# A change to a kernel

A Trainium2 kernel in raw Bass. Each change is traced through the code before it is run; then its result is given, and at the end why.

## The inputs

From the reference program:

~~~python
kernel_name = 'mk_seq_preln_d1_jaxref_r8_bb622b'
_drawn_inputs = setup_inputs
def setup_inputs(seed: int=0):
    np.random.seed(seed)
    _w = jnp.asarray
    def _L0_attn_setup():
        import jax, jax.numpy as jnp
        import numpy as np
        B, S, D, H = (4, 256, 128, 16)
        HD = D // H
        LN_EPS = 1e-05
        KERN_EPS = 1e-06
        def kernel_func(q, k):
            scores = jnp.einsum('bhqd,bhkd->bhqk', q, k) / jnp.sqrt(jnp.asarray(HD, q.dtype))
            w = jax.nn.relu(scores)
            return w / (jnp.sum(w, axis=-1, keepdims=True) + KERN_EPS)
        key = jax.random.key(seed)
        k1, k2, k3 = jax.random.split(key, 3)
        scale = 1.0 / np.sqrt(D)
        return {'x': jax.random.normal(k1, (B, S, D), dtype=jnp.float32), 'w_qkv': jax.random.normal(k2, (D, 3 * D), dtype=jnp.float32) * scale, 'w_out': jax.random.normal(k3, (D, D), dtype=jnp.float32) * scale, 'b_out': jnp.zeros((D,), dtype=jnp.float32), 'gamma': jnp.ones((D,), dtype=jnp.float32), 'beta': jnp.zeros((D,), dtype=jnp.float32)}
    _L0_attn_in = _L0_attn_setup()
    def _L0_ffn_setup():
        import jax, jax.numpy as jnp
        import numpy as np
        INPUT_SIZE = 128
        OUTPUT_SIZE = 128
        key = jax.random.key(seed)
        kx, kt, kp, ktn, kpn = jax.random.split(key, 5)
        x = jax.random.normal(kx, (8, 256, INPUT_SIZE), dtype=jnp.float32)
        theta = jax.random.normal(kt, (INPUT_SIZE, OUTPUT_SIZE), dtype=jnp.float32) * 0.02
        phi = jax.random.normal(kp, (INPUT_SIZE, OUTPUT_SIZE), dtype=jnp.float32) * 0.02
        theta_noise = jax.random.normal(ktn, (INPUT_SIZE, OUTPUT_SIZE), dtype=jnp.float32) * 0.01
        phi_noise = jax.random.normal(kpn, (INPUT_SIZE, OUTPUT_SIZE), dtype=jnp.float32) * 0.01
        return {'x': x, 'theta': theta, 'phi': phi, 'theta_noise': theta_noise, 'phi_noise': phi_noise}
    _L0_ffn_in = _L0_ffn_setup()
    _d = {'L0_attn_x': _L0_attn_in['x'], 'L0_attn_w_qkv': _L0_attn_in['w_qkv'], 'L0_attn_w_out': _L0_attn_in['w_out'], 'L0_attn_b_out': _L0_attn_in['b_out'], 'L0_attn_gamma': _L0_attn_in['gamma'], 'L0_attn_beta': _L0_attn_in['beta'], 'L0_ffn_theta': _L0_ffn_in['theta'], 'L0_ffn_phi': _L0_ffn_in['phi'], 'L0_ffn_theta_noise': _L0_ffn_in['theta_noise'], 'L0_ffn_phi_noise': _L0_ffn_in['phi_noise']}
    _x0 = _d['L0_attn_x']
    _d['L0_attn_x'] = jax.random.normal(jax.random.fold_in(jax.random.key(seed), 1), (1, 2048, 128), dtype=_x0.dtype)
    del _x0
    return _d
def setup_inputs(seed=0):
    import zlib
    import numpy as np
    out = dict(_drawn_inputs(seed))
    spreads = {'L0_attn_b_out': (0.0, 0.1), 'L0_attn_gamma': (1.0, 0.2), 'L0_attn_beta': (0.0, 0.1)}
    factors = {'L0_ffn_theta': 8.0, 'L0_ffn_theta_noise': 8.0}
    for name, (base, spread) in spreads.items():
        noise = np.random.default_rng([zlib.crc32(name.encode()), seed]).standard_normal(out[name].shape)
        drawn = base * np.exp(spread * noise) if base else spread * noise
        out[name] = jnp.asarray(drawn.astype(out[name].dtype))
    for name, factor in factors.items():
        out[name] = (out[name] * factor).astype(out[name].dtype)
    return out
~~~

## The kernel

This version passes the check below. Parts that the changes do not touch are left out, as marked.

~~~python
import math
from contextlib import ExitStack
import concourse.bass as bass
from concourse import mybir
F32 = mybir.dt.float32
F32R = mybir.dt.float32r
ALU = mybir.AluOpType
ACT = mybir.ActivationFunctionType
P = 128
S, D, H = 2048, 128, 16
HD = D // H
NT = S // P
TPC = 4
NC = NT // TPC
CW = TPC * P
G = 4
HPG = H // G
VW = 32
STEPS = G * NT
W_STEPS = 4
WARM_UP = 7
PSUM_PAIRS = 3
LAG = 2
FIRST_BOTH_LATE = ((4, 11, 13, 15), (3, 8, 10, 12, 14), (3, 5, 10, 12), (5, 8, 13))
DVE_BOTH_LATE = ((), (), (7,), (11,))
BOTH_LATE = ((3, 7, 11, 13, 15), (3, 5, 6, 8, 9, 11, 15), (3, 7, 11, 15), (3, 7, 11, 15))
LN_EPS = 1e-5
DEN_EPS = 1e-6 * math.sqrt(HD)
TWO_PI = 2 * math.pi
ROUND = 1.5 * 2.0**23
TWO_PI_PARTS = (6.28125, 0.0019340515136718750, TWO_PI - 6.28125 - 0.0019340515136718750)
PI_BELOW = 3.1415925
NORM_SEQ = 2
POST_SEQ = 7
class Own:
    def __init__(self, engine, sem, base=0):
        self.engine, self.sem, self.base, self.n = engine, sem, base, 0
    def later(self, instruction):
        self.n += 1
        instruction.then_inc(self.sem, 1)
    def wait(self):
        self.engine.wait_ge(self.sem, self.base + self.n)
    def __call__(self, instruction):
        self.later(instruction)
        self.wait()
def block_kernel(nc, x, w_qkv, w_out, b_out, gamma, beta, theta, phi, theta_noise, phi_noise, out):
    x_v = x.rearrange("o (p t) d -> p (o t) d", p=P)
    out_v = out.rearrange("o (p t) d -> p (o t) d", p=P)
    ctx = ExitStack()
    with ctx:
        def sb(name, shape, dt=F32):
            return ctx.enter_context(nc.sbuf_tensor(name, shape, dt))
        def sem(name):
            return ctx.enter_context(nc.semaphore(name))
        ident = sb("ident", [P, P])
        x_sb = sb("x_sb", [P, NT, D])
        xn = sb("xn", [P, NT, D])
        xT = sb("xT", [P, NT * P])
        wqkv_sb = sb("wqkv_sb", [P, 3 * D])
        w3 = sb("w3", [P, 3, D])
        w_rep = sb("w_rep", [P, 2, P])
        k_head = sb("k_head", [P, CW], F32R)
        q_head = sb("q_head", [P, CW], F32R)
        low_rows = sb("low_rows", [P, 2])
        wout_sb = sb("wout_sb", [P, D])
        bout_b = sb("bout_b", [P, D])
        gamma_b = sb("gamma_b", [P, D])
        beta_b = sb("beta_b", [P, D])
        k_hi = sb("k_hi", [P, S], F32R)
        k_lo = sb("k_lo", [P, S], F32R)
        q_hi = sb("q_hi", [P, S], F32R)
        q_lo = sb("q_lo", [P, S], F32R)
        k_rep = sb("k_rep", [P, G, S], F32R)
        q_rep = sb("q_rep", [P, G, CW], F32R)
        v_sb = sb("v_sb", [P, NT, H, VW])
        w_buf = sb("w_buf", [P, W_STEPS, HPG, CW])
        pv_sb = sb("pv_sb", [P, CW])
# ... lines 78 to 82 left out
        pv_dram = nc.dram_tensor("pv_dram", [G, HPG, VW, CW], F32).ap()
        inverse_dram = nc.dram_tensor("inverse_dram", [H, CW], F32).ap()
# ... lines 85 to 110 left out
        eps_dram = nc.dram_tensor("eps_dram", [NT, P], F32).ap()
# ... lines 112 to 117 left out
        sc = [ctx.enter_context(nc.psum_tensor(f"sc{i}", [P, 2, CW], F32)) for i in range(PSUM_PAIRS)]
        pv = [ctx.enter_context(nc.psum_tensor(f"pv{i}", [P, CW], F32)) for i in range(2)]
        xT_bank = [sc[0], pv[1][:, :], pv[1][:, :], pv[1][:, :]]
        k_bank = [pv[1][:, :], pv[0][:, :], pv[1][:, :], pv[1][:, :]]
        v_bank = [sc[2][:, 0, :], pv[1][:, :], pv[1][:, :], pv[1][:, :]]
        q_bank = [pv[1][:, :], pv[0][:, :], pv[1][:, :], pv[0][:, :]]
        x_loaded = [sem(f"x_loaded{c}") for c in range(NC)]
# ... lines 125 to 134 left out
        rep_done = sem("rep_done")
        k_head_ready = sem("k_head_ready")
        q_head_ready = sem("q_head_ready")
        rep_ready = sem("rep_ready")
# ... lines 139 to 216 left out
        def k_turn(c):
            return (4, 1, 2, 3)[c]
        def chunk(c):
            return bass.ds(c * TPC, TPC)
        class Part:
            def __init__(self, j, half=None):
                self.j, self.half = j, half
                self.n = j if half is None else j + half
                self.lo, self.tiles = (0, TPC) if half is None else (2 * half, 2)
                self.own = (post_own[half or 0], POST_SEQ * (0 if half else j))
                if half is None:
                    self.o_bank = self.y_bank = pv[1]
                    self.x1_bank = pv[0]
                else:
                    self.pv_bank, self.o_bank = sc[half][:, 0, :], sc[half][:, 1, :]
                    self.y_bank = sc[2][:, half, :]
                    self.x1_bank = self.pv_bank
            def sl(self):
                return slice(self.lo, self.lo + self.tiles)
            def cols(self):
                return slice(self.lo * P, (self.lo + self.tiles) * P)
            def all(self):
                return range(self.lo, self.lo + self.tiles)
            def rows(self):
                return bass.ds(self.j * TPC + self.lo, self.tiles)
            def pieces(self):
                if self.half is None:
                    return [(2 * self.j + i, range(2 * i, 2 * i + 2), pv[1]) for i in range(2)]
                return [(2 * (self.j + self.half) + i, range(self.lo + i, self.lo + i + 1), bank)
                        for i, bank in enumerate((self.o_bank, self.y_bank))]
        def pair_bank(c, s, late):
            return (2 * (STEPS * c + s) + late) % PSUM_PAIRS
        def act_takes_both(c, s):
            return s % NT in (BOTH_LATE if c else FIRST_BOTH_LATE)[s // NT]
        def dve_takes_both(c, s):
            return c == 0 and s % NT in DVE_BOTH_LATE[s // NT]
        def row(v, d):
            return v[:, :].unsqueeze(1).to_broadcast([P, d, D])
        with nc.Block() as block:
            @block.sync
            def _(sp):
                def replicate_q(c, g):
                    for j in range(4):
                        src = q_lo if j % 2 else q_hi
                        sp.dma_start(
                            q_rep[j:P:4, g, :].bitcast(F32),
                            src[32 * g:32 * g + 32, bass.ds(c * CW, CW)].bitcast(F32),
                        ).then_inc(q_loaded[g], 16)
                def replicate_k(g, lo, n, done, parts=range(4)):
                    for j in parts:
                        src = k_lo if j // 2 else k_hi
                        sp.dma_start(
                            k_rep[j:P:4, g, lo:lo + n].bitcast(F32),
                            src[32 * g:32 * g + 32, lo:lo + n].bitcast(F32),
                        ).then_inc(done, 16)
                def store(part):
                    sp.wait_ge(x2_ready, part.n + 1 if part.half is None else part.j + 2 * part.half + 2)
                    sp.dma_start(out_v[:, part.rows(), :], x2[:, part.sl(), :]).then_inc(stored, 16)
                def save_values(c, g):
                    m = G * c + g
                    sp.wait_ge(pv_out, m + 1)
                    if g == 0 and c > 0:
                        sp.wait_ge(raw_loaded, 16 * c)
                        sp.wait_ge(sums_loaded, 16 * c)
                    sp.dma_start(pv_dram[g].rearrange("i v q -> (i v) q"), pv_sb[:, :]).then_inc(pv_saved, 16)
# ... lines 282 to 296 left out
                def next_queries(c, g):
                    if c == 0:
                        sp.wait_ge(q_lo_ready, c + 2)
                    for s in scores:
                        sp.wait_ge(s, STEPS * c + NT * (g + 1))
                    replicate_q(c + 1, g)
# ... lines 303 to 345 left out
            def _(pool):
# ... lines 347 to 354 left out
                def pad_v(g):
                    heads = slice(HPG * g, HPG * (g + 1))
                    nc.gpsimd.memset(v_sb[:, :, heads, HD + 1:VW], 0.0).then_inc(v_pad, 1)
                pad_v(0)
                def means(c):
                    return mv[:, chunk(c), 0:1].to_broadcast([P, TPC, D])
                def normalise_x(c):
                    pool.wait_ge(rstd_ready, c + 1)
                    nc.gpsimd.tensor_tensor(xn[:, chunk(c), :], x_sb[:, chunk(c), :],
                                            means(c), ALU.subtract).then_inc(centred, 1)
                    pool.wait_ge(centred, c + 1)
                    nc.gpsimd.tensor_tensor(xn[:, chunk(c), :], xn[:, chunk(c), :],
                                            rstd[:, chunk(c)].unsqueeze(2).to_broadcast([P, TPC, D]),
                                            ALU.mult).then_inc(xn_ready, 1)
# ... lines 369 to 394 left out
                def scale_o(c, groups):
                    rows = slice(0, HPG * HD * groups)
                    pool.wait_ge(raw_loaded, 16 * (c + 1))
                    pool.wait_ge(scale_loaded, 16 * (c + 1))
                    if c > 0:
                        pool.wait_ge(proj_done, c)
                    nc.gpsimd.tensor_tensor(oT[rows, :], o_raw[rows, :], o_scale[rows, :],
                                            ALU.mult).then_inc(oT_ready if groups == G else oT_three, 1)
                def mean_again(part):
                    pool.wait_ge(x1_ready, part.n + 1)
                    nc.gpsimd.tensor_tensor(x2[:, part.sl(), :], x1[:, part.sl(), :],
                                            mv[:, part.rows(), 0:1].to_broadcast([P, part.tiles, D]),
                                            ALU.add).then_inc(mean_back, 1)
                def finish(part):
                    mean_again(part)
                    for n, tiles, _ in part.pieces():
                        sl = slice(tiles.start, tiles.stop)
                        pool.wait_ge(sq_ready, n + 1)
                        nc.gpsimd.tensor_tensor(mag[:, sl, :], sq[:, sl, 0, :], sq[:, sl, 1, :],
                                                ALU.add).then_inc(sum_ready, 1)
                    pool.wait_ge(mag_ready, 2 * part.n + 2)
                    pool.wait_ge(mean_back, part.n + 1)
                    nc.gpsimd.tensor_tensor(x2[:, :, :], x2[:, :, :], mag[:, :, :], ALU.add).then_inc(x2_ready, 1)
# ... lines 418 to 428 left out
                    nc.gpsimd.tensor_tensor(x_tail[:, 0, :, :], xn[:, last, :], row(bias_tail, TPC),
                                            ALU.add).then_inc(x_tail_centred, 1)
                    pool.wait_ge(x_tail_centred, 1)
                    nc.gpsimd.tensor_tensor(x_tail[:, 1, :, :], x_tail[:, 0, :, :], row(gamma_b, TPC),
                                            ALU.mult).then_inc(tail_ready, 1)
                nc.gpsimd.memset(eps_col[:, :], LN_EPS).then_inc(eps_ready, 1)
                scale_o(0, G)
                finish(Part(0))
                centred_tail()
                for c in range(1, NC - 1):
                    scale_o(c, G)
                    pool.wait_ge(x2_ready, c)
                    pool.wait_ge(stored, 16 * c)
                    finish(Part(c))
                scale_o(NC - 1, G - 1)
                pool.wait_ge(x2_ready, NC - 1)
                pool.wait_ge(stored, 16 * (NC - 1))
                for half in range(2):
                    mean_again(Part(NC - 1, half))
            @block.scalar
            def _(act):
                def root(c):
                    act.wait_ge(var_ready, c + 1)
                    nc.scalar.activation(rstd[:, chunk(c)], inv_var[:, chunk(c)], ACT.Sqrt).then_inc(rstd_ready, 1)
                def take_xT(c):
                    act.wait_ge(xT_done, c + 2)
                    nc.scalar.copy(xT[:, c * CW:(c + 1) * CW], xT_bank[c]).then_inc(xT_ready, 1)
                def take_k(c):
                    act.wait_ge(k_done, k_turn(c))
                    nc.scalar.copy(k_hi[:, c * CW:(c + 1) * CW], k_bank[c]).then_inc(k_hi_ready, 1)
                def take_q(c):
                    act.wait_ge(q_done, c + 1)
                    nc.scalar.copy(q_hi[:, c * CW:(c + 1) * CW], q_bank[c]).then_inc(q_hi_ready, 1)
                def take_v(c):
                    act.wait_ge(v_done, c + 1)
                    act.wait_ge(var_ready, c + 1)
                    nc.scalar.activation(v_sb[:, chunk(c), :, HD],
                                         inv_var[:, chunk(c)].unsqueeze(2).to_broadcast([P, TPC, H]), ACT.Sqrt)
                    for t in range(TPC):
                        n = c * TPC + t
                        last = nc.scalar.activation(v_sb[:, n, :, 0:HD],
                                                    v_bank[c][:, t * P:(t + 1) * P].rearrange("p (h d) -> p h d", h=H),
                                                    ACT.Copy, scale=inv_var[:, n:n + 1])
                    last.then_inc(v_ready, 1)
                def take_head(head, bank, n, ready, cols):
                    act.wait_ge(rep_done, n + 1)
                    nc.scalar.copy(head[:, cols], bank[:, cols]).then_inc(ready, 1)
                act.dma_start(x_sb[:, 2:TPC, :], x_v[:, 2:TPC, :]).then_inc(x_second, 16)
                act.wait_ge(ident_ready, 1)
                nc.scalar.activation(spare_act[:, :], ident[:, 0:1], ACT.Sqrt)
                for half in range(2):
                    act.wait_ge(xT_done, half + 1)
                    cols = slice(half * 2 * P, (half + 1) * 2 * P)
                    nc.scalar.copy(xT[:, cols], xT_bank[0][:, half, 0:2 * P]).then_inc(xT_ready, 1)
                take_xT(1)
                take_head(q_head, pv[0][:, :], 0, q_head_ready, slice(0, CW))
                take_head(k_head, sc[2][:, 1, :], 1, k_head_ready, slice(0, CW))
                take_v(0)
                def relu_step(c, s):
                    early, late = sc[pair_bank(c, s, 0)], sc[pair_bank(c, s, 1)]
                    act.wait_ge(scores[0], STEPS * c + s + 1)
                    none = dve_takes_both(c, s)
                    nc.scalar.activation(w_buf[:, s % W_STEPS, 0, :], early[:, 0, :],
                                         ACT.Relu).then_inc(relu[0], 2 if none else 1)
                    if none:
                        return
                    act.wait_ge(scores[1], STEPS * c + s + 1)
                    n = 2 if act_takes_both(c, s) else 1
                    nc.scalar.activation(w_buf[:, s % W_STEPS, 2:2 + n, :], late[:, 0:n, :],
                                         ACT.Relu).then_inc(relu[0], 1)
                def take_pv(m, bank):
                    act.wait_ge(pv_done, m + 1)
                    act.wait_ge(pv_saved, 16 * m)
                    nc.scalar.copy(pv_sb[:, :], bank[:, :]).then_inc(pv_out, 1)
                def trig():
                    act.wait_ge(angles_ready, 1)
                    nc.scalar.activation(ffn_w[:, :, :], angles[:, 0:2, :], ACT.Sin).then_inc(trig_done, 1)
                def sine_table():
                    nc.scalar.activation(spare_act[:, :], ident[:, 0:1], ACT.Sin)
                def sqrt_table():
                    nc.scalar.activation(spare_act[:, :], rstd[:, 0:1], ACT.Sqrt)
                def take_oT(part):
                    last = slice((G - 1) * HPG * HD, P)
                    act.wait_ge(oT_done, part.half + 1)
                    nc.scalar.copy(oT[last, part.cols()],
                                   part.o_bank[last, 0:part.tiles * P]).then_inc(oT_ready, 1)
                def post_root(part):
                    act.wait_ge(iv_ready[0], part.n + 1)
                    nc.scalar.activation(rs_p[:, part.sl()], iv_p[:, 0, part.sl()], ACT.Sqrt).then_inc(rs_ready, 1)
                def take_x1T(part):
                    act.wait_ge(x1T_done, part.n + 1)
                    nc.scalar.copy(x1T[:, part.cols()], part.x1_bank[:, 0:part.tiles * P]).then_inc(x1T_ready, 1)
                def square(part, i):
                    n, tiles, bank = part.pieces()[i]
                    act.wait_ge(ffn_done, n + 1)
                    nc.scalar.activation(sq[:, tiles.start:tiles.stop, :, :].rearrange("p t c d -> p (t c d)"),
                                         bank[:, 0:len(tiles) * 2 * D], ACT.Square).then_inc(sq_ready, 1)
                def magnitude(part, i):
                    n, tiles, _ = part.pieces()[i]
                    if i == 0:
                        act.wait_ge(iv_ready[1], part.n + 1)
                    act.wait_ge(sum_ready, n + 1)
                    for t in tiles:
                        last = nc.scalar.activation(mag[:, t, :], mag[:, t, :], ACT.Sqrt, scale=iv_p[:, 1, t:t + 1])
                    last.then_inc(mag_ready, 1)
                def after_pass(j):
                    part = Part(j)
                    return [((1, 4), lambda: post_root(part)), ((1, 13), lambda: take_x1T(part)),
                            ((2, 5), lambda: square(part, 0)), ((2, 9), lambda: square(part, 1)),
                            ((2, 13), lambda: magnitude(part, 0)), ((3, 5), lambda: magnitude(part, 1))]
                def run_pass(c, hooks):
                    for g in range(G):
                        for k in range(NT):
                            relu_step(c, NT * g + k)
                            if k == 1 and not c == g == 0:
                                take_pv(G * c + g - 1, pv[(g + 1) % 2])
                            for at, hook in hooks:
                                if at == (g, k):
                                    hook()
                run_pass(0, [((0, 0), lambda: take_k(1)), ((0, 1), lambda: take_xT(2)),
                             ((0, 2), lambda: take_v(1)), ((0, 3), lambda: take_k(2)), ((0, 4), lambda: take_xT(3)),
                             ((0, 5), lambda: take_k(3)), ((0, 6), lambda: take_k(0)), ((0, 7), lambda: take_q(0)),
                             ((0, 8), lambda: take_v(2)), ((0, 10), lambda: take_v(3)),
                             ((0, 12), lambda: root(0)), ((0, 12), lambda: root(1)),
                             ((0, 13), lambda: root(2)), ((0, 13), lambda: root(3)),
                             ((1, 8), lambda: take_q(1)), ((2, 8), lambda: take_q(2)),
                             ((3, 8), lambda: take_q(3)), ((2, 7), sine_table), ((2, 14), trig), ((3, 11), sqrt_table)])
                for c in range(1, NC):
                    run_pass(c, after_pass(c - 1))
                halves = [Part(NC - 1, 0), Part(NC - 1, 1)]
                act.wait_ge(pv_done, G * NC)
                act.wait_ge(pv_saved, 16 * (G * NC - 1))
                for part in halves:
                    nc.scalar.copy(pv_sb[:, part.cols()], pv[1][:, part.cols()]).then_inc(pv_out, 1)
                def tail_root(part):
                    act.wait_ge(tail_var, part.half + 1)
                    nc.scalar.activation(std_p[:, part.sl()], mv_p[:, part.sl(), 1], ACT.Sqrt,
                                         bias=eps_col[:, :]).then_inc(tail_std, 1)
                act.wait_ge(eps_ready, 1)
                for stage in (take_oT, tail_root, take_x1T):
                    for part in halves:
                        stage(part)
                for stage in (square, magnitude):
                    for part in halves:
                        stage(part, 0)
                        stage(part, 1)
            @block.vector
            def _(dve):
                own = Own(dve, ln_own)
                rows = Own(dve, rows_own)
                nc.vector.memset(averager[:, :], 1 / D).then_inc(averager_ready, 1)
                dve.wait_ge(ident_ready, 1)
                nc.vector.tensor_reduce(low_rows[:, 0:1], ident[:, :].rearrange("p (a j) -> p a j", j=2)[:, :, 1],
                                        mybir.AxisListType.X, ALU.add)
                rows(nc.vector.tensor_reduce(low_rows[:, 1:2], ident[:, :].rearrange("p (a j) -> p a j", j=4)[:, :, 2:4],
                                             mybir.AxisListType.XY, ALU.add))
                rows(nc.vector.tensor_scalar_mul(low_rows[:, :], low_rows[:, :], -1.0))
                def statistics(c):
                    dve.wait_ge(x_loaded[c], 16)
                    for t in range(c * TPC, (c + 1) * TPC):
                        if t == 2:
                            dve.wait_ge(x_second, 16)
                        last = nc.vector.bn_stats(stats[:, t, :], x_sb[:, t, :])
                    last.then_inc(stats_own, 1)
                def variance(c):
                    dve.wait_ge(stats_own, c + 1)
                    for t in range(c * TPC, (c + 1) * TPC):
                        last = nc.vector.bn_aggr(mv[:, t, :], stats[:, t, :])
                    own(last)
                    own(nc.vector.tensor_scalar_add(var_eps[:, chunk(c)], mv[:, chunk(c), 1], LN_EPS))
                    nc.vector.reciprocal(inv_var[:, chunk(c)], var_eps[:, chunk(c)]).then_inc(var_ready, 1)
                def low_part(lo, hi, hi_ready, lo_ready, c, bank, turn):
                    cols = slice(c * CW, (c + 1) * CW)
                    dve.wait_ge(hi_ready, turn)
                    nc.vector.tensor_tensor(lo[:, cols], bank, hi[:, cols].bitcast(F32),
                                            ALU.subtract).then_inc(lo_ready, 1)
                def take_k(c):
                    low_part(k_lo, k_hi, k_hi_ready, k_lo_ready, c, k_bank[c], k_turn(c))
                def take_q(c):
                    low_part(q_lo, q_hi, q_hi_ready, q_lo_ready, c, q_bank[c], c + 1)
                def low_rows_of(out, head, bank, n, ready, cols):
                    dve.wait_ge(ready, 1)
                    nc.vector.scalar_tensor_tensor(out=out[:, cols], in0=head[:, cols].bitcast(F32),
                                                   scalar=low_rows[:, n:n + 1], in1=bank[:, cols], op0=ALU.mult, op1=ALU.add).then_inc(rep_ready, 1)
                def take_weights():
                    centred_w = sc[2][:, 1, 0:3 * D].rearrange("p (h c d) -> p c h d", h=H, c=3)
                    dve.wait_ge(w_centred, 1)
                    for n in range(2):
                        nc.vector.tensor_copy(w_rep[:, n, :].rearrange("p (h d j) -> p h d j", h=HPG, j=4),
                                              centred_w[:, n, 0:HPG].unsqueeze(3).to_broadcast([P, HPG, HD, 4])
                                              ).then_inc(w_rep_ready, 1)
                    nc.vector.tensor_copy(w3[:, :, :].rearrange("p c (h d) -> p c h d", h=H),
                                          centred_w).then_inc(w3_ready, 1)
                statistics(0)
                take_weights()
                statistics(1)
                variance(0)
                low_rows_of(q_rep[:, 0, :], q_head, pv[0][:, :], 0, q_head_ready, slice(0, CW))
                low_rows_of(k_rep[:, 0, 0:CW], k_head, sc[2][:, 1, :], 1, k_head_ready, slice(0, P))
                low_rows_of(k_rep[:, 0, 0:CW], k_head, sc[2][:, 1, :], 1, k_head_ready, slice(P, CW))
                def relu_step(c, s):
                    early, late = sc[pair_bank(c, s, 0)], sc[pair_bank(c, s, 1)]
                    both = act_takes_both(c, s)
                    dve.wait_ge(scores[0], STEPS * c + s + 1)
                    nc.vector.tensor_scalar(w_buf[:, s % W_STEPS, 1, :], early[:, 1, :],
                                            0.0, None, ALU.max).then_inc(relu[1], 2 if both else 1)
                    if not both:
                        dve.wait_ge(scores[1], STEPS * c + s + 1)
                        n = 0 if dve_takes_both(c, s) else 1
                        nc.vector.tensor_scalar(w_buf[:, s % W_STEPS, 2 + n:4, :], late[:, n:2, :],
                                                0.0, None, ALU.max).then_inc(relu[1], 1)
                def normalise(half, bank, tiles):
                    own = Own(dve, norm_own, NORM_SEQ * half)
                    n = tiles.stop - tiles.start
                    pvT = bank[:, 0:n * P].rearrange("p (t i v) -> p t i v", t=n, i=HPG)
                    dve.wait_ge(pvT_done, half + 1)
                    first_tile = (NC - 1) * TPC
                    own(nc.vector.tensor_tensor(
                        den[:, tiles, :], pvT[:, :, :, HD],
                        eps_std[:, first_tile + tiles.start:first_tile + tiles.stop].unsqueeze(2).to_broadcast(
                            [P, n, HPG]), ALU.add))
                    own(nc.vector.reciprocal(den[:, tiles, :], den[:, tiles, :]))
                    nc.vector.tensor_tensor(
                        o_sb[:, tiles, (G - 1) * HPG * HD:].rearrange("p t (i d) -> p t i d", i=HPG),
                        pvT[:, :, :, 0:HD], den[:, tiles, :].unsqueeze(3).to_broadcast([P, n, HPG, HD]),
                        ALU.mult).then_inc(normed, 1)
                def invert_sums(c, groups):
                    rows = slice(0, HPG * HD * groups)
                    own = Own(dve, inverse_own, c)
                    dve.wait_ge(sums_loaded, 16 * (c + 1))
                    if c > 0:
                        dve.wait_ge(inverse_saved, 16 * c)
                    dve.wait_ge(eps_loaded, 16 * NC)
                    own(nc.vector.tensor_tensor(sums[rows, :], sums[rows, :], eps_spread[rows, c, :], ALU.add))
                    nc.vector.reciprocal(inverse[rows, :], sums[rows, :]).then_inc(inverse_ready, 1)
                def trig_angles(own):
                    both = angles[:, 0:2, :]
                    def add_noise():
                        dve.wait_ge(angles_loaded, 64)
                        own(nc.vector.tensor_tensor(both, both, angles[:, 2:4, :], ALU.add))
                    def in_turns():
                        nc.vector.tensor_scalar(turns[:, 0, :], angles[:, 0, :], 1 / TWO_PI, 0.25, ALU.mult, ALU.add)
                        own(nc.vector.tensor_scalar(turns[:, 1, :], angles[:, 1, :], 1 / TWO_PI, None, ALU.mult))
                    def whole_turns():
                        own(nc.vector.tensor_scalar_add(turns[:, :, :], turns[:, :, :], ROUND))
                        own(nc.vector.tensor_scalar_add(turns[:, :, :], turns[:, :, :], -ROUND))
                    def subtract(part):
                        own(nc.vector.scalar_tensor_tensor(out=both, in0=turns[:, :, :], scalar=-part, in1=both,
                                                           op0=ALU.mult, op1=ALU.add))
                    def clamp():
                        own(nc.vector.tensor_scalar_add(angles[:, 0, :], angles[:, 0, :], math.pi / 2))
                        nc.vector.tensor_scalar(both, both, PI_BELOW, -PI_BELOW, ALU.min,
                                                ALU.max).then_inc(angles_ready, 1)
                    return [add_noise, in_turns, whole_turns,
                            *(lambda part=part: subtract(part) for part in TWO_PI_PARTS), clamp]
                def residual(part):
                    if part.j == 0:
                        dve.wait_ge(consts_loaded, 64)
                        dve.wait_ge(xb_ready, 2 * NC - 1)
                    dve.wait_ge(proj_done, part.n + 1)
                    nc.vector.tensor_tensor(
                        y[:, part.sl(), :],
                        part.y_bank[:, 0:part.tiles * P].rearrange("p (t d) -> p t d", t=part.tiles),
                        xn[:, part.rows(), :], ALU.add).then_inc(y_ready, 1)
                    dve.wait_ge(y_ready, part.n + 1)
                def post_stats(part, src):
                    for t in part.all():
                        last = nc.vector.bn_stats(stats_p[:, t, :], src[:, t, :])
                    part.chain(last)
                def post_inverse(part, norm):
                    nc.vector.memset(spare[:, :], 0.0)
                    for t in part.all():
                        last = nc.vector.bn_aggr(mv_p[:, t, :], stats_p[:, t, :])
                    part.chain(last)
                    part.chain(nc.vector.tensor_scalar_add(iv_p[:, norm, part.sl()], mv_p[:, part.sl(), 1], LN_EPS))
                    nc.vector.reciprocal(iv_p[:, norm, part.sl()],
                                         iv_p[:, norm, part.sl()]).then_inc(iv_ready[norm], 1)
                def times_gamma(part, piece):
                    for t in part.all()[2 * piece:2 * piece + 2]:
                        last = nc.vector.scalar_tensor_tensor(out=y[:, t, :], in0=y[:, t, :], scalar=mv_p[:, t, 0:1],
                                                              in1=gamma_b[:, :], op0=ALU.subtract, op1=ALU.mult)
                    if piece == 1:
                        part.chain.later(last)
                def first_residual(part, piece):
                    dve.wait_ge(rs_ready, part.n + 1)
                    part.chain.wait()
                    for t in part.all()[2 * piece:2 * piece + 2]:
                        last = nc.vector.scalar_tensor_tensor(
                            out=x1[:, t, :], in0=y[:, t, :], scalar=rs_p[:, t:t + 1],
                            in1=x_sb[:, bass.ds(part.j * TPC + t, 1), :].rearrange("p o d -> p (o d)"),
                            op0=ALU.mult, op1=ALU.add)
                    if piece == 1:
                        last.then_inc(x1_ready, 1)
                        dve.wait_ge(x1_ready, part.n + 1)
                def centre_ffn_w():
                    dve.wait_ge(means_done, 1)
                    nc.vector.tensor_copy(eps_T[:, :], pv[0][0:NT, 2 * D:2 * D + P]).then_inc(eps_T_ready, 1)
                    both = ffn_w[:, :, :].rearrange("p c d -> p (c d)")
                    nc.vector.tensor_tensor(both, both, pv[0][:, 0:2 * D], ALU.subtract).then_inc(ffn_w_ready, 1)
                def start_chain(part):
                    part.chain = Own(dve, *part.own)
                    return part
                def after_pass(j):
                    part = start_chain(Part(j))
                    return [((0, 7), lambda: invert_sums(j, G)),
                            ((0, 13), lambda: residual(part)), ((0, 15), lambda: post_stats(part, y)),
                            ((1, 3), lambda: post_inverse(part, 0)), ((1, 5), lambda: times_gamma(part, 0)),
                            ((1, 6), lambda: times_gamma(part, 1)), ((1, 8), lambda: first_residual(part, 0)),
                            ((1, 9), lambda: first_residual(part, 1)), ((1, 11), lambda: post_stats(part, x1)),
                            ((1, 15), lambda: post_inverse(part, 1)),
                            ((3, 15), lambda: dve.wait_ge(x2_ready, part.n + 1))]
                def run_pass(c, hooks):
                    for g in range(G):
                        for k in range(NT):
                            relu_step(c, NT * g + k)
                            for at, hook in hooks:
                                if at == (g, k):
                                    hook()
                trig = Own(dve, trig_own)
                run_pass(0, [((0, 0), lambda: take_k(1)), ((0, 1), lambda: variance(1)),
                             ((0, 2), lambda: statistics(2)), ((0, 4), lambda: variance(2)),
                             ((0, 8), lambda: statistics(3)), ((0, 9), lambda: variance(3)),
                             ((0, 3), lambda: take_k(2)), ((0, 5), lambda: take_k(3)),
                             ((0, 6), lambda: take_k(0)), ((0, 7), lambda: take_q(0)),
                             ((1, 8), lambda: take_q(1)), ((2, 8), lambda: take_q(2)),
                             ((3, 8), lambda: take_q(3)), ((3, 13), centre_ffn_w)]
                         + list(zip(((1, 10), (1, 12), (1, 14), (2, 3), (2, 5), (2, 10), (2, 12)),
                                    trig_angles(trig))))
                def tail_means():
                    own = Own(dve, means_own)
                    nc.vector.tensor_reduce(row_means[:, 0:1], wout_sb[:, :], mybir.AxisListType.X, ALU.add)
                    own(nc.vector.tensor_reduce(row_means[:, 1:2], bout_b[:, :], mybir.AxisListType.X, ALU.add))
                    nc.vector.tensor_scalar_mul(row_means[:, :], row_means[:, :], 1 / D).then_inc(means_ready, 1)
                for c in range(1, NC):
                    run_pass(c, after_pass(c - 1) + ([((2, 4), tail_means)] if c == 1 else [])
                             + ([((3, 7), lambda: invert_sums(NC - 1, G - 1))] if c == NC - 1 else []))
                halves = [start_chain(Part(NC - 1, 0)), start_chain(Part(NC - 1, 1))]
                own = [Own(dve, tail_own[0]), Own(dve, tail_own[1])]
                def tail_stats(part):
                    dve.wait_ge(proj_done, part.n + 1)
                    for n, t in enumerate(part.all()):
                        last = nc.vector.bn_stats(stats_p[:, t, :], part.y_bank[:, n * P:(n + 1) * P])
                    own[part.half](last)
                def tail_variance(part):
                    for t in part.all():
                        last = nc.vector.bn_aggr(mv_p[:, t, :], stats_p[:, t, :])
                    last.then_inc(tail_var, 1)
                def tail_inverse(part):
                    dve.wait_ge(tail_std, part.half + 1)
                    own[part.half].later(nc.vector.reciprocal(rs_p[:, part.sl()], std_p[:, part.sl()]))
                def tail_x1(part):
                    dve.wait_ge(scaled_done, part.half + 1)
                    own[part.half].wait()
                    for n, t in enumerate(part.all()):
                        last = nc.vector.scalar_tensor_tensor(
                            out=x1[:, t, :], in0=pv[part.half][:, n * P:(n + 1) * P], scalar=rs_p[:, t:t + 1],
                            in1=x_sb[:, bass.ds(part.j * TPC + t, 1), :].rearrange("p o d -> p (o d)"),
                            op0=ALU.mult, op1=ALU.add)
                    last.then_inc(x1_ready, 1)
                    dve.wait_ge(x1_ready, part.n + 1)
                def tail_sum(part, i):
                    n, (t,), _ = part.pieces()[i]
                    dve.wait_ge(sq_ready, n + 1)
                    nc.vector.tensor_tensor(mag[:, t, :], sq[:, t, 0, :], sq[:, t, 1, :],
                                            ALU.add).then_inc(sum_ready, 1)
                def tail_finish(part, i):
                    n, (t,), _ = part.pieces()[i]
                    if i == 0:
                        dve.wait_ge(mean_back, part.n + 1)
                    dve.wait_ge(mag_ready, n + 1)
                    nc.vector.tensor_tensor(x2[:, t, :], x2[:, t, :], mag[:, t, :], ALU.add).then_inc(x2_ready, 1)
                for part in halves:
                    normalise(part.half, part.pv_bank, part.sl())
                first, second = halves
                tail_stats(first)
                tail_variance(first)
# ... lines 805 to 819 left out
            def _(pe):
                def transpose_first():
                    for t in range(TPC):
                        if t % 2 == 0:
                            pe.wait_ge(x_second if t else x_loaded[0], 16)
                        last = nc.tensor.transpose(xT_bank[0][:, t // 2, t % 2 * P:(t % 2 + 1) * P], x_sb[:, t, :], ident[:, :])
                        if t % 2:
                            last.then_inc(xT_done, 1)
                def project_rep(n, bank):
                    pe.wait_ge(w_rep_ready, n + 1)
                    nc.tensor.matmul(bank, w_rep[:, n, :], xT[:, 0:CW], start=True,
                                     stop=True).then_inc(rep_done, 1)
                def transpose_x(c):
                    pe.wait_ge(x_loaded[c], 16)
                    if c == 2:
                        pe.wait_ge(xT_ready, 3)
                    elif c == 3:
                        pe.wait_ge(k_hi_ready, k_turn(2))
                        pe.wait_ge(k_lo_ready, k_turn(2))
                    for t in range(TPC):
                        last = nc.tensor.transpose(xT_bank[c][:, t * P:(t + 1) * P], x_sb[:, c * TPC + t, :],
                                                   ident[:, :])
                    last.then_inc(xT_done, 1)
                def project_k(c):
                    pe.wait_ge(xT_ready, c + 2)
                    if c == 2:
                        pe.wait_ge(v_ready, 2)
                    elif c == 0:
                        pe.wait_ge(k_hi_ready, k_turn(3))
                        pe.wait_ge(k_lo_ready, k_turn(3))
                    nc.tensor.matmul(k_bank[c], w3[:, 1, :], xT[:, c * CW:(c + 1) * CW], start=True,
                                     stop=True).then_inc(k_done, 1)
                def project_q(c):
                    if c > 0:
                        pe.wait_ge(pv_out, c)
                    else:
                        pe.wait_ge(k_hi_ready, NC)
                        pe.wait_ge(k_lo_ready, NC)
                    nc.tensor.matmul(q_bank[c], w3[:, 0, :], xT[:, c * CW:(c + 1) * CW], start=True,
                                     stop=True).then_inc(q_done, 1)
                def project_v(c):
# ... lines 861 to 871 left out
                    last.then_inc(v_done, 1)
                def warm_up(n, bank):
                    for _ in range(n):
                        nc.tensor.matmul(bank[:, 0:P], ident[:, :], ident[:, :], start=True, stop=True)
                pe.wait_ge(ident_ready, 1)
                warm_up(WARM_UP, pv[0])
                transpose_first()
                pe.wait_ge(centring_ready, 1)
                pe.wait_ge(wqkv_loaded, 16)
                nc.tensor.matmul(sc[2][:, 1, 0:3 * D], x1T[:, 0:P], wqkv_sb[:, :], start=True,
                                 stop=True).then_inc(w_centred, 1)
                transpose_x(1)
                pe.wait_ge(xT_ready, 2)
                project_rep(0, pv[0][:, :])
                pe.wait_ge(w3_ready, 1)
                project_rep(1, sc[2][:, 1, :])
                pe.wait_ge(w3_ready, 1)
                project_v(0)
                def score_step(c, s):
# ... lines 891 to 903 left out
                    for half in range(2):
# ... lines 905 to 914 left out
                        for i in (2 * half, 2 * half + 1):
                            rows = slice(32 * i, 32 * i + 32)
                            last = nc.tensor.matmul(sc[buf][:, i % 2, :], k_rep[rows, g, k * P:(k + 1) * P],
                                                    q_rep[rows, g, :], start=True, stop=True)
                        last.then_inc(scores[half], 1)
                def value_step(c, s):
                    g, k = divmod(s, NT)
                    first = c == 0
                    bank = pv[g % 2]
                    for r in relu:
                        pe.wait_ge(r, 2 * (STEPS * c + s) + 2)
# ... lines 926 to 947 left out
                    for i in range(HPG):
                        last = nc.tensor.matmul(bank[32 * i:32 * i + 32, :], v_sb[:, k, HPG * g + i, :],
                                                w_buf[:, s % W_STEPS, i, :], start=(k == 0), stop=(k == NT - 1))
                    if k == NT - 1:
                        last.then_inc(pv_done, 1)
                def transpose_tiles(bank, src, tiles, done):
                    for n, t in enumerate(tiles):
                        last = nc.tensor.transpose(bank[:, n * P:(n + 1) * P], src(t), ident[:, :])
                    last.then_inc(done, 1)
                def transpose_pv(half, bank, tiles):
                    pe.wait_ge(pv_out, G * NC + half)
                    transpose_tiles(bank, lambda t: pv_sb[:, t * P:(t + 1) * P], tiles, pvT_done)
                def transpose_o(part):
                    pe.wait_ge(o_zero, 1)
                    pe.wait_ge(normed, part.half + 1)
                    transpose_tiles(part.o_bank, lambda t: o_sb[:, t, :], part.all(), oT_done)
                def project_out(part):
                    pe.wait_ge(oT_ready, part.n + 1)
                    if part.half is None:
                        pe.wait_ge(pv_out, G * (part.j + 1))
                    else:
                        pe.wait_ge(oT_three, 1)
                    for n, t in enumerate(part.all()):
                        last = nc.tensor.matmul(part.y_bank[:, n * P:(n + 1) * P], oT[:, t * P:(t + 1) * P],
                                                wout_sb[:, :], start=True, stop=True)
                    last.then_inc(proj_done, 1)
                def transpose_x1(part):
                    pe.wait_ge(x1_ready, part.n + 1)
                    if part.half is None:
                        pe.wait_ge(pv_out, G * part.j + G + 1)
                    transpose_tiles(part.x1_bank, lambda t: x1[:, t, :], part.all(), x1T_done)
                def ffn_means():
                    pe.wait_ge(averager_ready, 1)
                    pe.wait_ge(trig_done, 1)
                    pe.wait_ge(q_hi_ready, NC)
                    pe.wait_ge(q_lo_ready, NC)
                    nc.tensor.matmul(pv[0][:, 0:2 * D], averager[:, :], ffn_w[:, :, :].rearrange("p c d -> p (c d)"),
                                     start=True, stop=True)
                    pe.wait_ge(eps_std_ready, 1)
                    nc.tensor.transpose(pv[0][0:NT, 2 * D:2 * D + P], eps_std[:, :],
                                        ident[:, :]).then_inc(means_done, 1)
                def ffn(part, i):
                    n, tiles, bank = part.pieces()[i]
                    if i == 0:
                        pe.wait_ge(x1T_ready, part.n + 1)
                        if part.half is None:
                            pe.wait_ge(pv_out, G * part.j + G + 2)
                    elif part.half is None:
                        pe.wait_ge(sq_ready, n)
                    for m, t in enumerate(tiles):
                        last = nc.tensor.matmul(bank[:, m * 2 * D:(m + 1) * 2 * D], x1T[:, t * P:(t + 1) * P],
                                                ffn_w[:, :, :].rearrange("p c d -> p (c d)"), start=True, stop=True)
                    last.then_inc(ffn_done, 1)
                def after_pass(j):
                    part = Part(j)
                    return [((0, 12), lambda: project_out(part)),
                            ((1, 11), lambda: transpose_x1(part)), ((2, 4), lambda: ffn(part, 0)),
                            ((2, 8), lambda: ffn(part, 1))]
                def run_pass(c, hooks):
                    for s in range(STEPS):
                        score_step(c, s)
                        if s < LAG and c > 0:
                            value_step(c - 1, STEPS - LAG + s)
                        if s == 0:
                            if c == 0:
                                project_k(1)
                            continue
                        g, k = divmod(s - 1, NT)
                        for at, hook in hooks:
                            if at == (g, k):
                                hook()
                        if s >= LAG:
                            value_step(c, s - LAG)
                run_pass(0, [((0, 0), lambda: transpose_x(2)), ((0, 1), lambda: project_v(1)),
                             ((0, 2), lambda: project_k(2)), ((0, 3), lambda: transpose_x(3)),
                             ((0, 4), lambda: project_k(3)), ((0, 5), lambda: project_k(0)),
# ... lines 1024 to 1028 left out
                for c in range(1, NC):
                    run_pass(c, after_pass(c - 1))
                for s in range(STEPS - LAG, STEPS):
                    value_step(NC - 1, s)
                halves = [Part(NC - 1, 0), Part(NC - 1, 1)]
                first, second = halves
                def tail_x(part, which, bank):
                    nc.tensor.matmul(bank[:, 0:part.tiles * P], ident[:, :],
                                     x_tail[:, which, part.sl(), :].rearrange("p t d -> p (t d)"),
                                     start=True, stop=False)
                def project_tail(part, which, bank, done):
                    if which == 0:
                        pe.wait_ge(oT_ready, part.n + 1)
                        pe.wait_ge(oT_three, 1)
                    for n, t in enumerate(part.all()):
                        last = nc.tensor.matmul(bank[:, n * P:(n + 1) * P], oT[:, t * P:(t + 1) * P],
                                                wout_tail[:, which, :], start=False, stop=n == part.tiles - 1)
                    last.then_inc(done, 1)
# ... lines 1047 to 1064 left out
_INS = ["x", "w_qkv", "w_out", "b_out", "gamma", "beta", "theta", "phi", "theta_noise", "phi_noise"]
def kernel(**inputs):
# ... lines 1067 to 1071 left out
    for name in _INS:
# ... lines 1073 to 1075 left out
        args.append(nc.dram_tensor(f"{name}_dram", a.shape, mybir.dt.from_np(a.dtype), kind="ExternalInput").ap())
    args.append(nc.dram_tensor("out_dram", (1, S, D), F32, kind="ExternalOutput").ap())
# ... lines 1078 to 1081 left out
~~~

## The check

Each version is built for the chip and then run in the instruction-level simulator with its race detector on. The run must end, and the outputs must be finite and agree with the reference within bounds. A version can fail by a data race, a semaphore race, a deadlock, NaN or inf, wrong values, a read of memory that it has not written, or a refusal by the build. The simulator fills memory that was never written with NaN and refuses most reads of bytes that still belong to an earlier tile.

## Change 1, to the kernel above

~~~diff
--- before.py
+++ after.py
@@ -18,7 +18,7 @@
 VW = 32
 STEPS = G * NT
 W_STEPS = 4
-WARM_UP = 7
+WARM_UP = 6
 PSUM_PAIRS = 3
 LAG = 2
 FIRST_BOTH_LATE = ((4, 11, 13, 15), (3, 8, 10, 12, 14), (3, 5, 10, 12), (5, 8, 13))
@@ -482,7 +482,8 @@
                     nc.scalar.copy(xT[:, cols], xT_bank[0][:, half, 0:2 * P]).then_inc(xT_ready, 1)
                 take_xT(1)
                 take_head(q_head, pv[0][:, :], 0, q_head_ready, slice(0, CW))
-                take_head(k_head, sc[2][:, 1, :], 1, k_head_ready, slice(0, CW))
+                take_head(k_head, sc[2][:, 1, :], 1, k_head_ready, slice(0, P))
+                take_head(k_head, sc[2][:, 1, :], 1, k_head_ready, slice(P, CW))
                 take_v(0)
                 def relu_step(c, s):
                     early, late = sc[pair_bank(c, s, 0)], sc[pair_bank(c, s, 1)]
@@ -606,8 +607,8 @@
                     low_part(k_lo, k_hi, k_hi_ready, k_lo_ready, c, k_bank[c], k_turn(c))
                 def take_q(c):
                     low_part(q_lo, q_hi, q_hi_ready, q_lo_ready, c, q_bank[c], c + 1)
-                def low_rows_of(out, head, bank, n, ready, cols):
-                    dve.wait_ge(ready, 1)
+                def low_rows_of(out, head, bank, n, ready, cols, turn=1):
+                    dve.wait_ge(ready, turn)
                     nc.vector.scalar_tensor_tensor(out=out[:, cols], in0=head[:, cols].bitcast(F32),
                                                    scalar=low_rows[:, n:n + 1], in1=bank[:, cols], op0=ALU.mult, op1=ALU.add).then_inc(rep_ready, 1)
                 def take_weights():
@@ -621,11 +622,10 @@
                                           centred_w).then_inc(w3_ready, 1)
                 statistics(0)
                 take_weights()
-                statistics(1)
                 variance(0)
                 low_rows_of(q_rep[:, 0, :], q_head, pv[0][:, :], 0, q_head_ready, slice(0, CW))
                 low_rows_of(k_rep[:, 0, 0:CW], k_head, sc[2][:, 1, :], 1, k_head_ready, slice(0, P))
-                low_rows_of(k_rep[:, 0, 0:CW], k_head, sc[2][:, 1, :], 1, k_head_ready, slice(P, CW))
+                low_rows_of(k_rep[:, 0, 0:CW], k_head, sc[2][:, 1, :], 1, k_head_ready, slice(P, CW), 2)
                 def relu_step(c, s):
                     early, late = sc[pair_bank(c, s, 0)], sc[pair_bank(c, s, 1)]
                     both = act_takes_both(c, s)
@@ -745,7 +745,7 @@
                                 if at == (g, k):
                                     hook()
                 trig = Own(dve, trig_own)
-                run_pass(0, [((0, 0), lambda: take_k(1)), ((0, 1), lambda: variance(1)),
+                run_pass(0, [((0, 0), lambda: statistics(1)), ((0, 0), lambda: take_k(1)), ((0, 1), lambda: variance(1)),
                              ((0, 2), lambda: statistics(2)), ((0, 4), lambda: variance(2)),
                              ((0, 8), lambda: statistics(3)), ((0, 9), lambda: variance(3)),
                              ((0, 3), lambda: take_k(2)), ((0, 5), lambda: take_k(3)),
~~~

### Trace

1. The hunks, in order.
- `WARM_UP` goes from 7 to 6: one fewer identity matmul into `pv[0][:, 0:128]`, with no semaphore.
- ScalarE: the copy from `sc[2][:, 1, :]` to `k_head` is split into columns 0:128 and 128:512. `k_head_ready` now rises to 1, then to 2.
- `low_rows_of` gains `turn=1` and waits `ready >= turn`.
- VectorE: `statistics(1)` is removed from between `take_weights()` and `variance(0)`. It touches `stats`, `x_loaded[1]` and `stats_own`.
- The second `low_rows_of` on `k_rep[:, 0, 128:512]` waits `k_head_ready >= 2`.
- `statistics(1)` is placed as the first hook at (0, 0) of VectorE's pass 0.

2. `WARM_UP`. The matmuls carry `start=True, stop=True` and no increment. `project_rep(0, pv[0][:, :])` later overwrites all 512 columns with `start=True`. No count depends on how many warm-up matmuls ran, so six serve as well as seven.

3. Banks. `sc[2]` has shape `[128, 2, 512]` in fp32, so `sc[2][:, 1, :]` is 512 × 4 = 2048 bytes per partition, one whole bank, on partitions 0 to 127. `sc[2][:, 0, :]`, which is `v_bank[0]`, is the other bank. Column ranges 0:128 (bytes 0 to 511) and 128:512 (bytes 512 to 2047) of `sc[2][:, 1, :]` therefore lie in the same bank and cover all four quadrants.

4. The writer. `project_rep(1, sc[2][:, 1, :])` writes the bank and increments `rep_done` to 2 on the matmul itself. Both new `take_head` calls run `act.wait_ge(rep_done, n + 1)` with n = 1, so both wait for 2. Both copies come after TensorE's write. The ranges 0:128 and 128:512 together cover all 512 columns of `k_head`, so no column is left unwritten.

5. The SBUF side of the split. Copy A writes `k_head[:, 0:128]` and increments `k_head_ready`. Copy B writes `k_head[:, 128:512]` and increments it again.
- VectorE instruction V1 is the first k call. It waits for 1 and reads `head[:, 0:128]`.
- V2 is the second k call. It waits for 2 and reads `head[:, 128:512]`.
- The value 2 needs both increments, so V2 follows A and B on any schedule.
- The value 1 comes from A if ScalarE's increments arrive in the order of its queue. The Trainium skill, in PSUM — Partial Sum Buffer, calls that queue strict FIFO and says an update attached to an engine instruction fires at its completion.
- On that basis V1 reads bytes that A has written, and the `k_head` reads are covered.

6. The PSUM side of the split. V1 is `scalar_tensor_tensor(..., in1=bank[:, cols], ...)`, so besides `k_head` it reads `sc[2][:, 1, 0:128]` on VectorE. B is `nc.scalar.copy(head[:, cols], bank[:, cols])`, which reads `sc[2][:, 1, 128:512]` on ScalarE. Does anything keep V1 and B apart?
- In the passing version one copy read the whole bank and then raised `k_head_ready` to 1. Both VectorE reads waited for that 1, so ScalarE had left the bank before VectorE entered it.
- After the change, B waits only for `rep_done >= 2`, which already held for A. B names no semaphore that VectorE raises, and `rep_ready` is not among its waits.
- V1 waits only for `k_head_ready >= 1`, which A alone satisfies. The earlier VectorE waits are `q_head_ready >= 1`, `w_centred`, `stats_own` and `ln_own`, and none depends on B.
- When A completes, ScalarE proceeds to B, 384 columns long, and VectorE is released into V1, 128 columns long, at the same moment.
- The same skill page states that two different engines accessing one bank and quadrant at once collide. It includes a ScalarE read against a VectorE read, and disjoint columns of the bank. Colliding readers mostly receive wrong data, and the rule is to guard by bank and quadrant, not by address.

No semaphore chain links V1 and B in either direction. This is an unordered pair on one PSUM bank, and it lacks an order on every schedule.

7. V2 and later users of the bank. V2 waits for 2, so ScalarE has finished both reads before it starts. ScalarE's next work, `take_v(0)`, reads `v_bank[0]`, the other bank of `sc[2]`. `rep_ready` still receives three increments, one for q and two for k. TensorE next writes `sc[2]` at c = 0, s = 1, where `pair_bank(0, 1, 0)` = 2 % 3 = 2. The waits of `score_step` are left out, so that reuse cannot be traced. V2's increment does imply B's completion, through the wait for 2.

8. `statistics(1)` removed from the prologue. Its waits go with it: `x_loaded[1] >= 16`, and the branch `t == 2` does not fire for t = 4 to 7. `variance(0)` begins with `dve.wait_ge(stats_own, c + 1)`, which is 1, raised by the last `bn_stats` of `statistics(0)`. In the new order that is the only increment issued before the wait, so `bn_aggr` on `stats[:, 0:4, :]` follows its writers. Nothing else in the prologue reads chunk 1 of `x_sb` on VectorE.

9. `statistics(1)` in the pass. The VectorE order becomes `relu_step(0, 0)`, `statistics(1)`, `take_k(1)`, `relu_step(0, 1)`, `variance(1)`, `relu_step(0, 2)`, `statistics(2)`.
- `stats_own` reaches 2 at (0, 0), and `variance(1)` at (0, 1) waits for 2.
- It reaches 3 at (0, 2), and `variance(2)` at (0, 4) waits for 3.
- It reaches 4 at (0, 8), and `variance(3)` at (0, 9) waits for 4.

Each count matches its chunk. `stats[:, 4:8, :]` is written before `variance(1)` reads it. `statistics(1)` takes its wait on `x_loaded[1]` to the new place. TensorE's `transpose_x(1)` waits on that same load before any score step, so the value is already 16 by then and no cycle forms. `var_ready` still reaches 2 at (0, 1), ahead of ScalarE's `take_v(1)` at (0, 2), which waits `var_ready >= 2`.

10. Legality and liveness. The split copies have the same engine, memories and dtypes as before, with element-aligned slices: PSUM source and `F32R` destination. No buffer grows. The new wait for `k_head_ready >= 2` is met by B, which depends only on `rep_done` and earlier ScalarE work, so it cannot hang.

11. Weighing. The warm-up count, the move of `statistics(1)` and the SBUF reads of `k_head` all close, in steps 2, 5, 8 and 9. The fault that remains is in step 6: VectorE's read of `sc[2][:, 1, 0:128]` and ScalarE's read of `sc[2][:, 1, 128:512]` share a bank and all its quadrants with nothing ordering them. It occurs in the prologue, before the first score step. Both accesses are reads of disjoint bytes, so a detector that tracked only addresses would let the version pass. The check lists PSUM bank conflicts among its data races, so the forecast is a failure as a data race on that bank.

Verdict before the run: it fails with a data race (chance of passing: 12 in 100).

### Result

The version failed with a data race.

~~~text
PsumBankConflict: PSUM bank conflict (core 0): DVE READ(sc2) and the earlier Activation READ(sc2) both use PSUM bank 5, partitions 0-31, and nothing orders them: the earlier instruction is Activation instruction #8 and engine DVE is only synchronized with Activation instructions through #7.
Prior Instruction I-406 : ACT TensorCopy wait:S[rep_done]>=2 out=[dt.float32r@k_head_set+128:[[512, 128], [1, 384]]] in=[dt.float32@sc2_set+640:[[1024, 128], [1, 384]]]  update:S[k_head_ready]++1
Current Instruction I-1643 : DVE TensorScalarPtr wait:S[k_head_ready]>=1 out=[dt.float32r@k_rep_set:[[8192, 128], [1, 128]]] in=[dt.float32@k_head_set:[[512, 128], [1, 128]], dt.float32@low_rows_set+1:[[2, 128], [1, 1]], dt.float32@sc2_set+512:[[1024, 128], [1, 128]]] op0=AluOpType.mult reverse0=False op1=AluOpType.add reverse1=False apply_transpose=False is_tensor_scalar_addr=False is_scalar_tensor_tensor=True is_tensor_tensor_scan=False negate_second_output=False  update:S[rep_ready]++1
~~~

## Trying a fix

Step 6 found this: I-406 is copy B, with k_head_set+128, and I-1643 is V1, reading sc2_set+512. V1's k_head_ready>=1 covers Activation only through #7, while B is #8. B must wait for V1's rep_ready increment; raising V1's wait to 2 would undo the early start.

~~~diff
--- before.py
+++ after.py
@@ -484,4 +484,5 @@
                 take_head(q_head, pv[0][:, :], 0, q_head_ready, slice(0, CW))
                 take_head(k_head, sc[2][:, 1, :], 1, k_head_ready, slice(0, P))
+                act.wait_ge(rep_ready, 2)
                 take_head(k_head, sc[2][:, 1, :], 1, k_head_ready, slice(P, CW))
                 take_v(0)
~~~

rep_ready reaches 2 with the q call and V1, so the order on the bank becomes A, V1, B, V2. V1 needs only A, hence no cycle; the third rep_ready increment follows B and cannot satisfy the new wait early. The remaining risk lies in the left-out waits of score_step before TensorE reuses sc[2]: they likely still cover V2, which implies B. A pass is expected. Chance of passing: 90 in 100.

The patched version passed the check.

The pass confirms that ordering the second copy after V1 removes the conflict in the simulator (the patched version was not run on a chip). The patch cures the fault, keeps the split and gives up the overlap of that copy with V1. "V1 needs only A" is false: V1 also follows the q call, which waits `q_head_ready >= 1`, raised before A. "B must wait" is too strong: raising V1's wait to 2 would also order the pair, but it would hold V1 back until the second copy is done. The remark on `score_step` guesses at left-out lines.

## Why change 1 failed

The rule is the Trainium skill's, PSUM — Partial Sum Buffer: no two engines on one bank and quadrant at once, two reads of disjoint columns included. Before the change, the single copy over `slice(0, CW)` raised `k_head_ready` only after ScalarE had left the bank. By that page a chip is harmed too: overlap raises `PSUM_COLLISION` and readers mostly get wrong data (not run on a chip).

The trace in hindsight. Step 6 decided it, and step 3 supplied the bank size. Step 11 is false where it says that the check lists PSUM bank conflicts among its data races: the printed check names only a data race, and it is the message that shows a bank conflict counted as one. Step 7 is loose where it says that TensorE next writes `sc[2]` at s = 1: `project_v(0)` comes before any score step and serves `v_bank[0]`, which is `sc[2][:, 0, :]`, so the sentence can hold only for the bank `sc[2][:, 1, :]`. Step 6's list of earlier VectorE waits omits `ident_ready`, `rows_own`, `x_loaded[0]` and `x_second`, none of which depends on the second copy. The result settles step 11's doubt: the detector tracks banks, not only addresses. The patched version keeps the warm-up count, the split copies, the wait for 2 and the moved `statistics(1)`, which bears out steps 2, 4, 5, 8 and 9 in the simulator. Step 7 left TensorE's reuse of `sc[2]` open because the waits of `score_step` are left out; the pass shows no conflict there, but not which waits prevent it.

To carry over. When a PSUM evacuation is split into column pieces that each raise a semaphore, check whether the engine released by the first piece also reads or writes that bank in a quadrant that a later piece uses. If it does, order its access against every such piece: let it wait for the last piece, or let the next piece wait for its access, because two engines on disjoint columns of one bank and quadrant still collide.
